# A change to a kernel

A Trainium2 kernel in Tile for eight cores. Each change is traced through the code before it is run; then its result is given, and at the end why.

## The reference

~~~python
import numpy as np
import jax
import jax.numpy as jnp
def _softmax(x, axis=-1):
    return jax.nn.softmax(x, axis=axis)
def _gelu(x):
    return jax.nn.gelu(x, approximate=True)
def _silu(x):
    return jax.nn.silu(x)
def _sigmoid(x):
    return jax.nn.sigmoid(x)
def _layernorm(x, axis=-1, eps=1e-05):
    m = jnp.mean(x, axis=axis, keepdims=True)
    v = jnp.var(x, axis=axis, keepdims=True)
    return (x - m) / jnp.sqrt(v + eps)
def _scatter_add(tgt, idx, src, axis=0):
    return tgt.at[idx].add(src)
def _segment_sum(src, seg, n):
    return jax.ops.segment_sum(src, seg, n)
kernel_name = 'mk_prb_d1_jaxref_r4_a7c8ca'
def setup_float32(seed: int=0):
    np.random.seed(seed)
    _w = jnp.asarray
    def _L0_attn_setup():
        import jax, jax.numpy as jnp
        import numpy as np
        B, T, D_IN, D_PROJ, D_OUT, MEM = (8, 512, 256, 256, 256, 40)
        def _fsmn_memory(p, memory_weights):
            M = memory_weights.shape[0] - 1
            b, t, d = p.shape
            rhs = memory_weights[1:][::-1].T[:, None, :]
            lhs = jnp.pad(p.transpose(0, 2, 1), ((0, 0), (0, 0), (M - 1, 0)))
            band = jax.lax.conv_general_dilated(lhs, rhs, window_strides=(1,), padding='VALID', feature_group_count=d, dimension_numbers=('NCH', 'OIH', 'NCH')).transpose(0, 2, 1)
            cs = jnp.cumsum(p, axis=1)
            band_sum = cs - jnp.pad(cs, ((0, 0), (M, 0), (0, 0)))[:, :t]
            total = cs[:, -1:]
            return band + memory_weights[0] * (total - band_sum)
        key = jax.random.key(0)
        k1, k2, k3, k4 = jax.random.split(key, 4)
        x = jax.random.normal(k1, (B, T, D_IN), dtype=jnp.float32)
        lim1 = np.sqrt(6.0 / (D_IN + D_PROJ))
        lim2 = np.sqrt(6.0 / (D_PROJ + D_OUT))
        limm = np.sqrt(6.0 / (MEM + 1 + D_PROJ))
        W1 = jax.random.uniform(k2, (D_IN, D_PROJ), minval=-lim1, maxval=lim1, dtype=jnp.float32)
        W2 = jax.random.uniform(k3, (D_PROJ, D_OUT), minval=-lim2, maxval=lim2, dtype=jnp.float32)
        mw = jax.random.uniform(k4, (MEM + 1, D_PROJ), minval=-limm, maxval=limm, dtype=jnp.float32)
        mw = mw.at[0].set(0.0)
        bias1 = jnp.ones((D_PROJ,), dtype=jnp.float32)
        bias2 = jnp.ones((D_OUT,), dtype=jnp.float32)
        return {'input_data': x, 'W1': W1, 'bias1': bias1, 'W2': W2, 'bias2': bias2, 'memory_weights': mw}
    _L0_attn_in = _L0_attn_setup()
    def _L0_ffn_setup():
        import jax, jax.numpy as jnp
        import numpy as np
        THRESH_FACTOR = 0.7
        def ternary_quantize(w):
            delta = THRESH_FACTOR * jnp.mean(jnp.abs(w))
            return jnp.where(w > delta, 1.0, jnp.where(w < -delta, -1.0, 0.0)).astype(w.dtype)
        key = jax.random.key(0)
        k1, k2, k3 = jax.random.split(key, 3)
        B, S, D_IN, D_OUT = (8, 1024, 256, 256)
        inp = {'input': jax.random.normal(k1, (B, S, D_IN), dtype=jnp.float32), 'weight': jax.random.normal(k2, (D_OUT, D_IN), dtype=jnp.float32) * (1.0 / np.sqrt(D_IN)), 'alpha': jnp.ones((1,), dtype=jnp.float32), 'bias': jax.random.normal(k3, (D_OUT,), dtype=jnp.float32) * (1.0 / np.sqrt(D_IN))}
        return inp
    _L0_ffn_in = _L0_ffn_setup()
    _d = {'L0_attn_input_data': _L0_attn_in['input_data'], 'L0_attn_W1': _L0_attn_in['W1'], 'L0_attn_bias1': _L0_attn_in['bias1'], 'L0_attn_W2': _L0_attn_in['W2'], 'L0_attn_bias2': _L0_attn_in['bias2'], 'L0_attn_memory_weights': _L0_attn_in['memory_weights'], 'L0_ffn_weight': _L0_ffn_in['weight'], 'L0_ffn_alpha': _L0_ffn_in['alpha'], 'L0_ffn_bias': _L0_ffn_in['bias']}
    _x0 = _d['L0_attn_input_data']
    _d['L0_attn_input_data'] = jax.random.normal(jax.random.fold_in(jax.random.key(0), 1), (2, 2048, 256), dtype=_x0.dtype)
    del _x0
    return _d
def reference_float32(L0_attn_input_data, L0_attn_W1, L0_attn_bias1, L0_attn_W2, L0_attn_bias2, L0_attn_memory_weights, L0_ffn_weight, L0_ffn_alpha, L0_ffn_bias):
    def _L0_attn_ref(input_data, W1, bias1, W2, bias2, memory_weights):
        import jax, jax.numpy as jnp
        import numpy as np
        B, T, D_IN, D_PROJ, D_OUT, MEM = (8, 512, 256, 256, 256, 40)
        def _fsmn_memory(p, memory_weights):
            M = memory_weights.shape[0] - 1
            b, t, d = p.shape
            rhs = memory_weights[1:][::-1].T[:, None, :]
            lhs = jnp.pad(p.transpose(0, 2, 1), ((0, 0), (0, 0), (M - 1, 0)))
            band = jax.lax.conv_general_dilated(lhs, rhs, window_strides=(1,), padding='VALID', feature_group_count=d, dimension_numbers=('NCH', 'OIH', 'NCH')).transpose(0, 2, 1)
            cs = jnp.cumsum(p, axis=1)
            band_sum = cs - jnp.pad(cs, ((0, 0), (M, 0), (0, 0)))[:, :t]
            total = cs[:, -1:]
            return band + memory_weights[0] * (total - band_sum)
        p = jnp.matmul(input_data, W1) + bias1
        p = _fsmn_memory(p, memory_weights)
        return jnp.matmul(p, W2) + bias2
    def _L0_ffn_ref(input, weight, alpha, bias):
        import jax, jax.numpy as jnp
        import numpy as np
        THRESH_FACTOR = 0.7
        def ternary_quantize(w):
            delta = THRESH_FACTOR * jnp.mean(jnp.abs(w))
            return jnp.where(w > delta, 1.0, jnp.where(w < -delta, -1.0, 0.0)).astype(w.dtype)
        w_ternary = ternary_quantize(weight)
        w_eff = w_ternary * alpha
        out = jnp.einsum('bsd,od->bso', input, w_eff) + bias
        return out
    x = L0_attn_input_data
    xn = _layernorm(x, axis=-1)
    x = x + _L0_attn_ref(xn, L0_attn_W1, L0_attn_bias1, L0_attn_W2, L0_attn_bias2, L0_attn_memory_weights) + _L0_ffn_ref(xn, L0_ffn_weight, L0_ffn_alpha, L0_ffn_bias)
    return x
_drawn_inputs = setup_float32
def setup_float32(seed=0):
    import zlib
    import numpy as np
    out = dict(_drawn_inputs(seed))
    spreads = {'L0_attn_bias1': (1.0, 0.6), 'L0_attn_bias2': (1.0, 0.6)}
    factors = {'L0_ffn_bias': 8.0}
    for name, (base, spread) in spreads.items():
        noise = np.random.default_rng([zlib.crc32(name.encode()), seed]).standard_normal(out[name].shape)
        drawn = base * np.exp(spread * noise) if base else spread * noise
        out[name] = jnp.asarray(drawn.astype(out[name].dtype))
    for name, factor in factors.items():
        out[name] = (out[name] * factor).astype(out[name].dtype)
    return out
def setup_inputs():
    return {k: jnp.asarray(v).astype(jnp.bfloat16) for k, v in setup_float32(0).items()}
def reference(**inputs):
    out = reference_float32(**{k: v.astype(jnp.float32) for k, v in inputs.items()})
    return jax.tree.map(lambda v: v.astype(jnp.bfloat16), out)
~~~

## The kernel

This version passes the check below.

~~~python
import ml_dtypes
import numpy as np
import concourse.bass as bass
from concourse import mybir
from concourse.libnrt import (
    PhysicalAddress,
    get_dma_mask_from_physical,
    logical_to_physical_core_id,
)
ET = mybir.EngineType
AF = mybir.ActivationFunctionType
ALU = mybir.AluOpType
BF = mybir.dt.bfloat16
F32 = mybir.dt.float32
TOK = 512
T = 2048
D = 256
N = 128
HALO = 39
S0 = N - HALO
S1 = 256 - 2 * S0
WIN = {
    0: (((4, "h"), (0, "o")), 0, S0),
    1: (((0, "a"), (1, "b")), S0, S1),
    2: (((1, "f"),), S0 + S1, S0),
    3: (((1, "h"), (2, "o")), 256, S0),
    4: (((2, "a"), (3, "b")), 256 + S0, S1),
    5: (((3, "f"),), 256 + S0 + S1, S0),
}
ORDER = (1, 2, 3, 0)
def _tables():
    tau = np.arange(N)
    k = np.arange(64)
    ang = 2 * np.pi * np.outer(tau, k) / N
    F = np.zeros((N, N))
    F[:, :64] = np.cos(ang)
    F[:, 64:] = -np.sin(ang)
    F[:, 64] = (-1.0) ** tau
    t_out = np.arange(HALO, N)
    ango = 2 * np.pi * np.outer(k, t_out) / N
    G = np.zeros((N, S0))
    G[:64] = 2 / N * np.cos(ango)
    G[64:] = -2 / N * np.sin(ango)
    G[0] = 1 / N
    G[64] = ((-1.0) ** t_out) / N
    GS = np.zeros((N, S0))
    GS[1:64] = G[65:]
    GS[65:] = -G[1:64]
    def rows(lo, src):
        t = np.zeros((N, src.shape[1]))
        t[lo : lo + len(src)] = src
        return t
    j = np.arange(40)
    A = np.concatenate([np.cos(2 * np.pi * np.outer(j, k) / N)] * 2, 1)
    B = np.concatenate([-np.sin(2 * np.pi * np.outer(j, k) / N)] * 2, 1)
    A[:, 64] = (-1.0) ** j
    B[:, 0] = 0
    B[:, 64] = 0
    def chan(f):
        return rows(0, np.concatenate([-f.sum(0)[None], f]))
    vec = np.zeros((N, 2))
    vec[0] = (T / 4 - 10, 1)
    vec[1:41, 0] = 0.25
    parts = [
        {"f": F, "id": np.eye(N)},
        {"fa": chan(A), "fb": chan(B), "vec": vec, "a": rows(S0 - HALO, F[: N - S0 + HALO]), "b": rows(0, F[N - S0 + HALO :][:HALO])},
        {"g": G, "gs": GS, "h": rows(S0, F[:HALO]), "o": rows(0, F[HALO:])},
    ]
    rk = np.zeros((8, 10, 2 * N))
    dpad = -F[:HALO].sum(0)
    for r in range(8):
        rk[r, 4 * (r // 4) : 4 * (r // 4) + 4, :N] = 1
        rk[r, 8:10, :N] = 1
        if r % 4 == 0:
            rk[r, 0, N:] = dpad
    bf = ml_dtypes.bfloat16
    where = {}
    tabs = []
    for i, p in enumerate(parts):
        c = 0
        for name, t in p.items():
            where[name] = (i, c, t.shape[1])
            c += t.shape[1]
        tabs.append(np.concatenate(list(p.values()), 1).astype(bf))
    return tabs, where, rk.astype(bf)
def input_shard_spec():
    return {}
def _phys(arm, rank):
    base = arm.logical - arm.logical % 8
    return logical_to_physical_core_id(base + rank, arm.node_id_4, trn_type="TRN2")
def kernel(tc, ins, outs):
    nc = tc.nc
    x = ins["L0_attn_input_data"][:, :, :]
    out = outs[0][:, :, :]
    tabs, where, rk_np = _tables()
    tab_d = [nc.inline_tensor(t, name=f"fsmn_tab{i}") for i, t in enumerate(tabs)]
    rk_d = nc.inline_tensor(rk_np, name="fsmn_rk")
    zero_d = nc.inline_tensor(np.zeros((HALO, D), ml_dtypes.bfloat16), name="fsmn_zero")
    def halves(ap):
        return ap.rearrange("(n p) f -> p n f", p=128)
    with (
        tc.sbuf_pool(name="sbuf", bufs=1) as pool,
        tc.psum_pool(name="pxh", bufs=2) as pxh,
        tc.psum_pool(name="pp", bufs=2) as ppp,
        tc.psum_pool(name="py", bufs=2) as pyp,
        tc.psum_pool(name="pm", bufs=1) as pmp,
        tc.manual_schedule(engines={ET.PE, ET.Activation, ET.DVE, ET.Pool, ET.SP}),
    ):
        xt = pool.tile([128, 5, D], BF, name="xt")
        tab_s = [pool.tile([128, t.shape[1]], BF, name=f"tab{i}") for i, t in enumerate(tabs)]
        wf = pool.tile([128, 2, D], BF, name="wf")
        w1 = pool.tile([128, 2, D], BF, name="w1")
        w2 = pool.tile([128, 2, D], BF, name="w2")
        mwb = pool.tile([128, D], BF, name="mwb")
        b1p = pool.tile([128, D], BF, name="b1p")
        rk = pool.tile([128, 2 * N], BF, name="rk")
        al = pool.tile([128, 1], BF, name="al")
        sall = pool.tile([128, D], BF, name="sall")
        every = pool.tile([128, 8, 4, D], BF, name="every")
        def tab(name, lo=0, n=None):
            i, c, size = where[name]
            return tab_s[i][:, c + lo : c + lo + (n or size)]
        ident = tab("id")
        oneb = pool.tile([128, D], BF, name="oneb")
        nc.vector.memset(oneb[:], 1.0)
        nc.vector.memset(b1p[:], 0.0)
        nc.vector.memset(sall[:], 0.0)
        with tc.collective(
            replica_groups=[list(range(8))], shared_outs=[sall[0:8, :], every[:]], sems=9
        ) as cc:
            eps = pool.tile([128, 1], F32, name="eps")
            nc.vector.memset(eps[:], 1e-5)
            nc.vector.memset(mwb[:], 0.0)
            nc.vector.memset(xt[:, 4, :], 0.0)
            nc.vector.memset(rk[:], 0.0)
            dl = pool.tile([128, 128], F32, name="dl")
            nc.vector.memset(dl[:], 0.7 / (D * D))
            fac = pool.tile([128, 3], BF, name="fac")
            nc.vector.memset(fac[:, 0:1], 2.0)
            nc.vector.memset(fac[:, 1:2], -1.0)
            nc.vector.memset(fac[:, 2:3], 1.0)
            warm = pool.tile([128, 1], F32, name="warm")
            nc.scalar.activation(warm[:], eps[:], AF.Sqrt)
            for arm in tc.SwitchCoreId(engines=[ET.SP], n=256):
                r = arm.logical % 8
                b, base = r // 4, (r % 4) * TOK
                def tiles(lo, hi):
                    return x[b, base + lo * 128 : base + hi * 128, :].rearrange("(n p) f -> p n f", p=128)
                nc.sync.dma_start(out=xt[:, 0:2, :], in_=tiles(0, 2))
                nc.sync.dma_start(out=xt[:, 2:4, :], in_=tiles(2, 4))
                nc.sync.dma_start(out=tab_s[0][:], in_=tab_d[0][:, :])
                nc.sync.dma_start(out=wf[:], in_=halves(ins["L0_ffn_weight"][:, :]))
                nc.sync.dma_start(out=mwb[0:41, :], in_=ins["L0_attn_memory_weights"][:, :])
                nc.sync.dma_start(out=tab_s[1][:], in_=tab_d[1][:, :])
                nc.sync.dma_start(out=w1[:], in_=halves(ins["L0_attn_W1"][:, :]))
                nc.sync.dma_start(out=w2[:], in_=halves(ins["L0_attn_W2"][:, :]))
                nc.sync.dma_start(out=tab_s[2][:], in_=tab_d[2][:, :])
                halo = x[b, base - HALO : base, :] if r % 4 else zero_d[:, :]
                nc.sync.dma_start(out=xt[S0:, 4, :], in_=halo)
                nc.sync.dma_start(out=rk[0:10, :], in_=rk_d[r, :, :])
            nc.gpsimd.dma_start(out=b1p[0:1, :], in_=ins["L0_attn_bias1"][None, :])
            alpha = ins["L0_ffn_alpha"][None, :]
            nc.gpsimd.dma_start(
                out=al[:], in_=bass.AP(tensor=alpha.tensor, offset=alpha.offset, ap=[[0, 128], [1, 1]])
            )
            ms = pmp.tile([128, 8], F32, name="ms", tag="b")
            pf = pmp.tile([128, 2, D], F32, name="pf", tag="a")
            mv = pool.tile([128, 5, 2], F32, name="mv")
            rs = pool.tile([128, 5], F32, name="rs")
            nm = pool.tile([128, 5], F32, name="nm")
            st = [pool.tile([128, 6], F32, name=f"st{t}") for t in range(5)]
            xn = [pool.tile([128, D], BF, name=f"xn{t}") for t in range(5)]
            xs = [pool.tile([128, 2, N], BF, name=f"xs{w}") for w in range(6)]
            z = [pool.tile([128, 2, D], BF, name=f"z{w}") for w in range(6)]
            xnT = pool.tile([128, 2, TOK], BF, name="xnT")
            ys = pool.tile([128, 2, TOK], BF, name="ys")
            ab = pool.tile([128, 2, D], F32, name="ab")
            xh, pw, po, ob, yp = {}, {}, {}, {}, {}
            junk = pyp.tile([128, D], F32, name="junk", tag="y")
            def dummy(n):
                for _ in range(n):
                    nc.tensor.matmul(junk[:], oneb[:, 0:128], oneb[:], start=True, stop=True)
            def bn(t):
                nc.vector.bn_stats(st[t][:], xt[:, t, :])
            def ag(t):
                nc.vector.bn_aggr(mv[:, t, :], st[t][:])
            def sqrt(a, b):
                nc.scalar.activation(rs[:, a:b], mv[:, a:b, 1], AF.Sqrt, bias=eps[:])
            def recip(a, b):
                nc.vector.reciprocal(rs[:, a:b], rs[:, a:b])
            def neg_mean(t):
                nc.vector.scalar_tensor_tensor(
                    nm[:, t : t + 1], mv[:, t, 0:1], -1.0, rs[:, t : t + 1], ALU.mult, ALU.mult
                )
            def norm(t, eng):
                if eng is nc.scalar:
                    nc.scalar.activation(
                        xn[t][:], xt[:, t, :], AF.Identity, bias=nm[:, t : t + 1], scale=rs[:, t : t + 1]
                    )
                else:
                    eng.tensor_scalar(
                        xn[t][:], xt[:, t, :], mv[:, t, 0:1], rs[:, t : t + 1], ALU.subtract, ALU.mult
                    )
            def X(w):
                pieces, _, _ = WIN[w]
                xh[w] = pxh.tile([128, 2, 2, N], F32, name="xh")
                for c in range(2):
                    for i, (tt, name) in enumerate(pieces):
                        nc.tensor.matmul(
                            xh[w][:, 0, c, :],
                            xn[tt][:, c * 128 : (c + 1) * 128],
                            tab(name),
                            start=(i == 0),
                            stop=(i == len(pieces) - 1),
                        )
            def E(w, t):
                for c in range(2):
                    nc.tensor.matmul(
                        xh[w][:, 1, c, :], xn[t][:, c * 128 : (c + 1) * 128], ident, start=True, stop=True
                    )
            def evx(w):
                nc.scalar.activation(xs[w][:], xh[w][:, 0, :, :], AF.Copy)
            def eve(w, t):
                nc.scalar.activation(xnT[:, :, t * 128 : (t + 1) * 128], xh[w][:, 1, :, :], AF.Copy)
            def P(w):
                pw[w] = ppp.tile([128, D], F32, name="pw", tag="pw")
                for c in range(2):
                    nc.tensor.matmul(
                        pw[w][:], xs[w][:, c, :], w1[:, c, :], start=(c == 0), stop=(c == 1 and w > 0)
                    )
                if w == 0:
                    nc.tensor.matmul(pw[w][:], rk[:, N:], b1p[:], start=False, stop=True)
            def Z(w):
                nc.vector.tensor_tensor(
                    z[w][:], pw[w][:, None, :].broadcast_to([128, 2, D]), ab[:], ALU.mult
                )
            def Y(w):
                nj = WIN[w][2]
                yp[w] = pyp.tile([128, 2, S0], F32, name="yp", tag="y")
                for c in range(2):
                    for a, g in enumerate(("g", "gs")):
                        nc.tensor.matmul(
                            yp[w][:, c, 0:nj],
                            z[w][:, a, c * 128 : (c + 1) * 128],
                            tab(g, 0, nj),
                            start=(a == 0),
                            stop=(a == 1),
                        )
            def evy(w):
                _, t0, nj = WIN[w]
                nc.scalar.activation(ys[:, :, t0 : t0 + nj], yp[w][:, :, 0:nj], AF.Copy)
            def out_a(b):
                po[b] = pmp.tile([128, D], F32, name="po", tag="a" if b % 2 else "b")
                tb = slice(b * 128, (b + 1) * 128)
                for c in range(2):
                    nc.tensor.matmul(po[b][:], xnT[:, c, tb], wt[:, c, :], start=(c == 0), stop=False)
            def out_b(b):
                tb = slice(b * 128, (b + 1) * 128)
                for c in range(2):
                    nc.tensor.matmul(po[b][:], ys[:, c, tb], w2[:, c, :], start=False, stop=False)
                nc.tensor.matmul(po[b][:], rk[:, 0:N], sall[:], start=False, stop=True)
            def evo(b):
                ob[b] = every[:, 0, b, :]
                nc.vector.tensor_tensor(ob[b], po[b][:], xt[:, b, :], ALU.add)
            def S(t):
                for c in range(2):
                    nc.tensor.matmul(
                        ms[:, c : c + 1],
                        xn[t][:, c * 128 : (c + 1) * 128],
                        oneb[:, 0:1],
                        start=(t == 1 and c == 0),
                        stop=(t == 3 and c == 1),
                    )
            def R(v, first):
                for c in range(2):
                    nc.tensor.matmul(
                        rr[0:1, :], v[:, c : c + 1], w2[:, c, :], start=(first and c == 0), stop=(not first and c == 1)
                    )
            pd = pyp.tile([128, 8], F32, name="pd", tag="y")
            pt = ppp.tile([128, 2, D], F32, name="pt", tag="pw")
            scol = pool.tile([128, 2], BF, name="scol")
            mwv = pool.tile([128, 6], F32, name="mwv")
            pdv = mwv[:, 2:6].rearrange("p (c k) -> p c k", k=2)
            wq, mw0 = pdv[:, :, 0], pdv[:, :, 1]
            ub = pool.tile([128, 2], BF, name="ub")
            vb = pool.tile([128, 2], BF, name="vb")
            srow = pool.tile([1, D], BF, name="srow")
            sc = pool.tile([128, 4], F32, name="sc")
            wpos = pool.tile([128, 2, D], BF, name="wpos")
            wsum = pool.tile([128, 1], F32, name="wsum")
            wfT = pool.tile([128, 2, D], BF, name="wfT")
            t1 = pool.tile([128, 2, D], BF, name="t1")
            t2 = pool.tile([128, 2, D], BF, name="t2")
            wt = pool.tile([128, 2, D], BF, name="wt")
            dummy(14)
            bn(1)
            bn(0)
            ag(1)
            bn(2)
            ag(0)
            bn(3)
            for ic in range(2):
                for oc in range(2):
                    nc.tensor.matmul(
                        pt[:, ic, oc * 128 : (oc + 1) * 128],
                        wf[:, oc, ic * 128 : (ic + 1) * 128],
                        ident,
                        start=True,
                        stop=True,
                    )
            sqrt(0, 2)
            nc.gpsimd.tensor_scalar(wpos[:], wf[:], 0.0, None, ALU.max)
            nc.gpsimd.dma_start(out=sall[8:9, :], in_=ins["L0_attn_bias2"][None, :])
            nc.gpsimd.dma_start(out=sall[9:10, :], in_=ins["L0_ffn_bias"][None, :])
            ag(2)
            recip(0, 2)
            ag(3)
            neg_mean(0)
            norm(1, nc.vector)
            nc.scalar.activation(wfT[:, 0, :], pt[:, 0, :], AF.Copy)
            sqrt(2, 4)
            norm(0, nc.scalar)
            for k, cf in enumerate(("fa", "fb")):
                nc.tensor.matmul(pf[:, k, :], tab(cf), mwb[:], start=True, stop=True)
            recip(2, 4)
            X(2)
            E(2, 1)
            for c in range(2):
                nc.tensor.matmul(
                    pd[:, 4 + 2 * c : 6 + 2 * c],
                    mwb[:, c * 128 : (c + 1) * 128],
                    tab("vec"),
                    start=True,
                    stop=True,
                )
            for c in range(2):
                nc.tensor.matmul(
                    pd[:, 2 + c : 3 + c], b1p[:, c * 128 : (c + 1) * 128], oneb[:, 0:1], start=True, stop=True
                )
            norm(2, nc.vector)
            norm(3, nc.vector)
            evx(2)
            S(1)
            S(0)
            S(2)
            for i, (src, f) in enumerate(((wf, 1), (wpos, 0))):
                for k in range(4):
                    nc.tensor.matmul(
                        pd[:, 0:1],
                        src[:, k // 2, k % 2 * 128 : (k % 2 + 1) * 128],
                        fac[:, f : f + 1],
                        start=(i == 0 and k == 0),
                        stop=(i == 1 and k == 3),
                    )
            S(3)
            nc.vector.tensor_copy(wsum[:], pd[:, 0:1])
            nc.vector.tensor_copy(sc[:, 2:3], al[:])
            nc.vector.tensor_scalar(sc[:, 3:4], al[:], -1.0, None, ALU.mult)
            nc.vector.tensor_copy(mwv[:], pd[:, 2:8])
            nc.vector.tensor_copy(scol[:], ms[:, 0:2])
            nc.vector.tensor_tensor(ub[:], wq, mwv[:, 0:2], ALU.mult)
            nc.tensor.matmul(pd[:, 1:2], dl[:], wsum[:], start=True, stop=True)
            P(2)
            for c in range(2):
                for k in range(2):
                    nc.tensor.matmul(
                        ms[:, 2 + c : 3 + c],
                        w1[:, k, c * 128 : (c + 1) * 128],
                        scol[:, k : k + 1],
                        start=(k == 0),
                        stop=(k == 1),
                    )
            nc.scalar.activation(ab[:], pf[:], AF.Copy)
            nc.vector.tensor_copy(sc[:, 0:1], pd[:, 1:2])
            nc.vector.tensor_scalar(sc[:, 1:2], pd[:, 1:2], -1.0, None, ALU.mult)
            nc.vector.tensor_tensor(vb[:], ms[:, 2:4], mw0, ALU.mult)
            X(1)
            rr = pmp.tile([128, D], F32, name="rr", tag="a")
            R(ub, True)
            R(vb, False)
            nc.scalar.activation(wfT[:, 1, :], pt[:, 1, :], AF.Copy)
            eve(2, 1)
            evx(1)
            Z(2)
            P(1)
            nc.scalar.activation(srow[:], rr[0:1, :], AF.Copy)
            inc = cc.remote_dma_broadcast_einops(
                sall[0:8, :], srow[:], remote_sem=cc.sems[0], repeat="R p f -> S (R p) f"
            )
            cc.wait_inc(cc.sems[0], inc, acquire=[sall[0:8, :]])
            nc.vector.tensor_scalar(t1[:], wfT[:], sc[:, 0:1], sc[:, 2:3], ALU.is_gt, ALU.mult)
            nc.vector.tensor_scalar(t2[:], wfT[:], sc[:, 1:2], sc[:, 3:4], ALU.is_lt, ALU.mult)
            nc.gpsimd.tensor_tensor(wt[:], t1[:], t2[:], ALU.add)
            Z(1)
            X(3)
            E(1, 0)
            E(3, 2)
            Y(2)
            evx(3)
            evy(2)
            eve(1, 0)
            P(3)
            Z(3)
            X(4)
            E(4, 3)
            Y(1)
            evy(1)
            evx(4)
            bn(4)
            out_a(1)
            P(4)
            out_b(1)
            ag(4)
            eve(3, 2)
            sqrt(4, 5)
            Z(4)
            evo(1)
            recip(4, 5)
            X(5)
            evx(5)
            Y(3)
            evy(3)
            norm(4, nc.vector)
            out_a(2)
            P(5)
            eve(4, 3)
            Z(5)
            Y(4)
            evy(4)
            X(0)
            evx(0)
            out_b(2)
            P(0)
            evo(2)
            Z(0)
            out_a(3)
            Y(5)
            evy(5)
            out_b(3)
            evo(3)
            out_a(0)
            Y(0)
            evy(0)
            out_b(0)
            evo(0)
            orows = out.rearrange("a t f -> (a t) f").rearrange("(r t) f -> t r f", r=8)
            for arm in tc.SwitchCoreId(engines=[ET.Pool, ET.SP], n=256):
                r = arm.logical % 8
                dst = _phys(arm, 0)
                if r:
                    mask = get_dma_mask_from_physical(_phys(arm, r), dst)
                    for b in ORDER:
                        cc.remote_dma(
                            every[:, r, b, :],
                            ob[b],
                            remote_sem=cc.sems[1 + 2 * b + (r >= 4)],
                            pid=PhysicalAddress.from_phys(dst).pnc,
                            routing_id=arm.pa.rid,
                            dma_engine_mask=mask,
                        )
                else:
                    cc.wait_entry_barrier(synchronizes=[every[:, 1:8]])
                    for b in ORDER:
                        t0 = b * 128
                        for far, (lo, hi) in enumerate(((0, 4), (4, 8))):
                            n = sum(
                                bin(get_dma_mask_from_physical(_phys(arm, s), dst)).count("1")
                                for s in range(max(lo, 1), hi)
                            )
                            cc.wait_inc(cc.sems[1 + 2 * b + far], n, acquire=[every[:, lo:hi, b, :]])
                            nc.sync.dma_start(out=orows[t0 : t0 + 128, lo:hi, :], in_=every[:, lo:hi, b, :])
~~~

## The check

Each version is built for the chip and then run in the instruction-level simulator with its race detector on. The run must end, and the outputs must be finite and agree with the reference within bounds. A version can fail by a data race, a semaphore race, a deadlock, NaN or inf, wrong values, a read of memory that it has not written, or a refusal by the build. The simulator fills memory that was never written with NaN and refuses most reads of bytes that still belong to an earlier tile. Tile gives a tile its slot at its first write; tiles of one tag take their slots in the order in which the code first writes them, while other ready work may be reordered; a deadlock over slots is found when the kernel is built.

## Change 1, to the kernel above

~~~diff
--- before.py
+++ after.py
@@ -135,10 +135,11 @@
             nc.vector.memset(rk[:], 0.0)
             dl = pool.tile([128, 128], F32, name="dl")
             nc.vector.memset(dl[:], 0.7 / (D * D))
-            fac = pool.tile([128, 3], BF, name="fac")
+            fac = pool.tile([128, 4], BF, name="fac")
             nc.vector.memset(fac[:, 0:1], 2.0)
-            nc.vector.memset(fac[:, 1:2], -1.0)
-            nc.vector.memset(fac[:, 2:3], 1.0)
+            nc.vector.memset(fac[:, 1:2], -2.0)
+            nc.vector.memset(fac[:, 2:3], -1.0)
+            nc.vector.memset(fac[:, 3:4], 1.0)
             warm = pool.tile([128, 1], F32, name="warm")
             nc.scalar.activation(warm[:], eps[:], AF.Sqrt)
             for arm in tc.SwitchCoreId(engines=[ET.SP], n=256):
@@ -221,7 +222,9 @@
             def evx(w):
                 nc.scalar.activation(xs[w][:], xh[w][:, 0, :, :], AF.Copy)
             def eve(w, t):
-                nc.scalar.activation(xnT[:, :, t * 128 : (t + 1) * 128], xh[w][:, 1, :, :], AF.Copy)
+                nc.scalar.activation(
+                    xnT[:, :, t * 128 : (t + 1) * 128], xh[w][:, 1, :, :], AF.Identity, scale=nal[:]
+                )
             def P(w):
                 pw[w] = ppp.tile([128, D], F32, name="pw", tag="pw")
                 for c in range(2):
@@ -276,7 +279,8 @@
                     nc.tensor.matmul(
                         rr[0:1, :], v[:, c : c + 1], w2[:, c, :], start=(first and c == 0), stop=(not first and c == 1)
                     )
-            pd = pyp.tile([128, 8], F32, name="pd", tag="y")
+            pd = pyp.tile([128, 6], F32, name="pd", tag="y")
+            pq = pyp.tile([128, 4], F32, name="pq", tag="y")
             pt = ppp.tile([128, 2, D], F32, name="pt", tag="pw")
             scol = pool.tile([128, 2], BF, name="scol")
             mwv = pool.tile([128, 6], F32, name="mwv")
@@ -285,12 +289,12 @@
             ub = pool.tile([128, 2], BF, name="ub")
             vb = pool.tile([128, 2], BF, name="vb")
             srow = pool.tile([1, D], BF, name="srow")
-            sc = pool.tile([128, 4], F32, name="sc")
+            sc = pool.tile([128, 2], F32, name="sc")
+            nal = pool.tile([128, 1], F32, name="nal")
             wpos = pool.tile([128, 2, D], BF, name="wpos")
-            wsum = pool.tile([128, 1], F32, name="wsum")
+            wsum = pool.tile([128, 2], F32, name="wsum")
             wfT = pool.tile([128, 2, D], BF, name="wfT")
             t1 = pool.tile([128, 2, D], BF, name="t1")
-            t2 = pool.tile([128, 2, D], BF, name="t2")
             wt = pool.tile([128, 2, D], BF, name="wt")
             dummy(14)
             bn(1)
@@ -317,17 +321,16 @@
             ag(3)
             neg_mean(0)
             norm(1, nc.vector)
-            nc.scalar.activation(wfT[:, 0, :], pt[:, 0, :], AF.Copy)
             sqrt(2, 4)
             norm(0, nc.scalar)
-            for k, cf in enumerate(("fa", "fb")):
-                nc.tensor.matmul(pf[:, k, :], tab(cf), mwb[:], start=True, stop=True)
+            nc.tensor.matmul(pf[:, 0, :], tab("fa"), mwb[:], start=True, stop=True)
             recip(2, 4)
             X(2)
             E(2, 1)
+            S(1)
             for c in range(2):
                 nc.tensor.matmul(
-                    pd[:, 4 + 2 * c : 6 + 2 * c],
+                    pd[:, 2 + 2 * c : 4 + 2 * c],
                     mwb[:, c * 128 : (c + 1) * 128],
                     tab("vec"),
                     start=True,
@@ -335,32 +338,31 @@
                 )
             for c in range(2):
                 nc.tensor.matmul(
-                    pd[:, 2 + c : 3 + c], b1p[:, c * 128 : (c + 1) * 128], oneb[:, 0:1], start=True, stop=True
+                    pd[:, c : c + 1], b1p[:, c * 128 : (c + 1) * 128], oneb[:, 0:1], start=True, stop=True
                 )
             norm(2, nc.vector)
             norm(3, nc.vector)
             evx(2)
-            S(1)
+            for i, (src, f) in enumerate(((wf, 1), (wpos, 0))):
+                for k in range(4):
+                    nc.tensor.matmul(
+                        pq[:, 0:2],
+                        src[:, k // 2, k % 2 * 128 : (k % 2 + 1) * 128],
+                        fac[:, 2 * f : 2 * f + 2],
+                        start=(i == 0 and k == 0),
+                        stop=(i == 1 and k == 3),
+                    )
             S(0)
             S(2)
-            for i, (src, f) in enumerate(((wf, 1), (wpos, 0))):
-                for k in range(4):
-                    nc.tensor.matmul(
-                        pd[:, 0:1],
-                        src[:, k // 2, k % 2 * 128 : (k % 2 + 1) * 128],
-                        fac[:, f : f + 1],
-                        start=(i == 0 and k == 0),
-                        stop=(i == 1 and k == 3),
-                    )
             S(3)
-            nc.vector.tensor_copy(wsum[:], pd[:, 0:1])
-            nc.vector.tensor_copy(sc[:, 2:3], al[:])
-            nc.vector.tensor_scalar(sc[:, 3:4], al[:], -1.0, None, ALU.mult)
-            nc.vector.tensor_copy(mwv[:], pd[:, 2:8])
+            nc.tensor.matmul(pf[:, 1, :], tab("fb"), mwb[:], start=True, stop=True)
+            nc.scalar.activation(ab[:], pf[:], AF.Copy)
+            nc.vector.tensor_copy(mwv[:], pd[:])
+            nc.vector.tensor_copy(wsum[:], pq[:, 0:2])
             nc.vector.tensor_copy(scol[:], ms[:, 0:2])
             nc.vector.tensor_tensor(ub[:], wq, mwv[:, 0:2], ALU.mult)
-            nc.tensor.matmul(pd[:, 1:2], dl[:], wsum[:], start=True, stop=True)
-            P(2)
+            nc.vector.tensor_scalar(nal[:], al[:], -1.0, None, ALU.mult)
+            X(1)
             for c in range(2):
                 for k in range(2):
                     nc.tensor.matmul(
@@ -370,64 +372,62 @@
                         start=(k == 0),
                         stop=(k == 1),
                     )
-            nc.scalar.activation(ab[:], pf[:], AF.Copy)
-            nc.vector.tensor_copy(sc[:, 0:1], pd[:, 1:2])
-            nc.vector.tensor_scalar(sc[:, 1:2], pd[:, 1:2], -1.0, None, ALU.mult)
+            P(2)
             nc.vector.tensor_tensor(vb[:], ms[:, 2:4], mw0, ALU.mult)
-            X(1)
+            nc.tensor.matmul(pq[:, 2:4], dl[:], wsum[:], start=True, stop=True)
             rr = pmp.tile([128, D], F32, name="rr", tag="a")
             R(ub, True)
             R(vb, False)
-            nc.scalar.activation(wfT[:, 1, :], pt[:, 1, :], AF.Copy)
-            eve(2, 1)
             evx(1)
+            nc.scalar.activation(wfT[:], pt[:], AF.Copy)
             Z(2)
+            nc.vector.tensor_copy(sc[:], pq[:, 2:4])
             P(1)
             nc.scalar.activation(srow[:], rr[0:1, :], AF.Copy)
             inc = cc.remote_dma_broadcast_einops(
                 sall[0:8, :], srow[:], remote_sem=cc.sems[0], repeat="R p f -> S (R p) f"
             )
             cc.wait_inc(cc.sems[0], inc, acquire=[sall[0:8, :]])
-            nc.vector.tensor_scalar(t1[:], wfT[:], sc[:, 0:1], sc[:, 2:3], ALU.is_gt, ALU.mult)
-            nc.vector.tensor_scalar(t2[:], wfT[:], sc[:, 1:2], sc[:, 3:4], ALU.is_lt, ALU.mult)
-            nc.gpsimd.tensor_tensor(wt[:], t1[:], t2[:], ALU.add)
+            nc.vector.tensor_scalar(t1[:], wfT[:], sc[:, 0:1], None, ALU.is_gt)
             Z(1)
+            nc.vector.scalar_tensor_tensor(wt[:], wfT[:], sc[:, 1:2], t1[:], ALU.is_lt, ALU.subtract)
+            eve(2, 1)
+            E(1, 0)
+            Y(2)
+            eve(1, 0)
             X(3)
-            E(1, 0)
             E(3, 2)
-            Y(2)
+            X(4)
             evx(3)
             evy(2)
-            eve(1, 0)
-            P(3)
-            Z(3)
-            X(4)
-            E(4, 3)
             Y(1)
             evy(1)
             evx(4)
+            P(3)
+            Z(3)
+            out_a(1)
+            eve(3, 2)
+            out_b(1)
+            P(4)
+            evo(1)
             bn(4)
-            out_a(1)
-            P(4)
-            out_b(1)
+            Z(4)
             ag(4)
-            eve(3, 2)
             sqrt(4, 5)
-            Z(4)
-            evo(1)
-            recip(4, 5)
+            E(4, 3)
             X(5)
             evx(5)
             Y(3)
             evy(3)
-            norm(4, nc.vector)
+            recip(4, 5)
             out_a(2)
             P(5)
+            norm(4, nc.vector)
             eve(4, 3)
             Z(5)
             Y(4)
+            X(0)
             evy(4)
-            X(0)
             evx(0)
             out_b(2)
             P(0)
~~~

### Trace

1. The hunks in order.
 - `fac` grows to [128,4], holding 2, -2, -1, 1.
 - `eve` changes from Copy to Identity with `scale=nal[:]`.
 - `pd` shrinks to 6 columns, and `pq` [128,4] joins tag "y".
 - `sc` becomes [128,2], `wsum` [128,2], `nal` is new, and `t2` goes.
 - The early `wfT[:, 0]` copy goes, and the `pf` matmul for "fb" moves later.
 - `S(1)` moves earlier, and the `pd` columns shift down by 2.
 - The weight sum goes to `pq[:, 0:2]`, and `ab` moves up.
 - The `mwv`, `wsum` and `scol` copies are reordered. `X(1)` moves before `P(2)`, and `dl` writes `pq[:, 2:4]`.
 - There is one `wfT` copy from `pt`. `wt` comes from one DVE instruction instead of Pool.
 - The window loop is reordered: E(1,0), Y(2), X(3), X(4), P(3), out(1), P(4), E(4,3), X(5), norm(4), X(0).

2. Threshold arithmetic. With `f=1` (wf) the moving operand is `fac[:, 2:4]` = (-1, 1). With `f=0` (wpos) it is `fac[:, 0:2]` = (2, -2). Column 0 is 2·Σmax(w,0) − Σw = Σ|w|, and column 1 is its negation. `dl` holds 0.7/(D·D), so `pq[:, 2:4]` = (δ, −δ), and `sc` copies both columns. `sc[:, 2:4]` has no remaining reader.

3. Sign of the ternary product. `t1` = (w > δ), and `wt` = (w < −δ) − `t1`, which is −1 for large w and +1 for small w, the negated ternary. `xnT` now holds −α·xn. The product in `out_a` is therefore α·xn·ternary. Does another reader use `xnT` unscaled? Only `out_a` reads it. All four blocks get the scale, through eve(2,1), eve(1,0), eve(3,2) and eve(4,3). With α = 1 the bf16 values change in sign only.

4. Operands of the new instructions. `nal` is F32 [128,1], written by DVE from `al` before the first `eve`. The Trainium skill's ScalarE page allows a per-partition pointer scale. The default bias was already accepted for `nc.scalar.activation(warm[:], eps[:], AF.Sqrt)`. The `scalar_tensor_tensor` inputs `wfT` and `t1` are both SBUF tiles from partition 0, as is the pointer `sc[:, 1:2]`, so no quadrants differ. `wt` holds only −1, 0 and 1, exact in bf16.

5. `pd` columns. `pd[:, c]` holds the bias1 columns and `pd[:, 2+2c:4+2c]` the vec pair. `mwv` copies all 6, so `mwv[:, 0:2]` is bias and `mwv[:, 2:6]` is (wq, mw0) per chunk. That matches `pdv`, which the diff leaves alone. Columns 0..5 are all written.

6. Tag "y", 2 slots, in first-write order: junk, pd, pq, yp2, yp1, yp3, yp4 and so on. pq takes junk's slot, and junk's last accessor is a dummy matmul far earlier on PE. yp2 needs pd free, which follows the `mwv` copy. Could yp1 wait on something behind it? It needs pq free, whose last reader is the `sc` copy. DVE reaches that after Z(2), which needs P(2) and `ab`, and PE issues P(2) and `pq[:, 2:4]` before Y(2). Y(3) needs evy(2) and Y(4) needs evy(1); both precede on ACT.

7. Accumulation bits. A start clears the bits of the whole bank on the 32-partition quadrants that its output touches. The eight-matmul `pq` group is contiguous, and the later start on `pq[:, 2:4]` comes after it is complete. In `ms`, S(1) c=0 starts; c=1 finds clear bits and overwrites; S(0), S(2) and S(3) add. The matmuls placed between S(1) and S(0) write pd and pq, which are other banks. `ms[:, 2:4]` starts after S(3), and its `scol` operand orders it after the DVE read. `pf[:, 1]` starts later in pf's bank, but `pf[:, 0]` is a finished single matmul and keeps its data.

8. Tags "a" and "b". Tag "a" runs pf, rr, po1, po3. rr waits for the `ab` activation, which needs only the two pf matmuls. po1 waits for `srow`, which precedes eve(2,1) on ACT. po3 waits for evo(1). Tag "b" runs ms, po2, po0: po2 needs the `vb` read, and po0 needs evo(2). None points backward.

9. Tag "pw". pt takes one slot and pw2 the other. P(1) can take pt's slot, which the single `wfT` activation frees. On ACT that stands after evx(1), which needs only X(1), issued earlier on PE. P(3) needs Z(2), P(4) needs Z(1), P(5) needs Z(3), and P(0) needs Z(4). DVE runs Z(2), sc, t1, Z(1), wt, Z(3), evo(1), bn(4), Z(4). Z(1) needs P(1), which PE issues well before P(4).

10. `xh` slots. The order is xh2, xh1, xh3, xh4, xh5, xh0.
 - X(3) needs eve(2,1), which needs E(2,1) and `nal`.
 - X(4) needs eve(1,0). E(1,0) now stands before X(3) on PE, and eve(1,0) before evx(3) on ACT.
 - X(5) needs eve(3,2), which ACT issues after evx(4); X(4) is earlier on PE.
 - X(0) needs a slot, which evx(5) frees on ACT ahead of eve(4,3). Is E(4,3) issued before it? Yes, before X(5). ACT reaches eve(4,3) after evx(5) and evy(3), whose producers X(5) and Y(3) also precede X(0) on PE.
 
 E(4,3) writes a bank that evx(4) reads; both access tile `xh[4]`, and Tile orders same-bank accesses of one tensor.

11. Cross-engine loop through evo(1). DVE waits at evo(1) for out_b(1). That needs evy(2), evy(1), wt, sall and xnT block 1; all but sall are produced ahead of sqrt(4,5) on ACT or ahead of evo(1) on DVE, and the `srow` that this core broadcasts into sall is ahead of sqrt(4,5) on ACT. The sum over block 1 (tokens 128..255) needs windows 1 (89..166) and 2 (167..255). sqrt(4,5) then waits for ag(4), and recip(4,5) waits for the square root. evx(5) and evy(3) follow on ACT, and no work that ag(4) needs stands behind them. norm(4) precedes X(0)'s read of xn[4], and Z(5) follows it on DVE with P(5) already issued. Block 2 (256..383) needs windows 3 and 4, and out_b(2) comes after Y(4).

12. The exchange. `srow`, the broadcast and its `cc.wait_inc` keep their order and count; `acquire=[sall[0:8, :]]` still guards the matmul on `sall`. Moving `wt` to DVE removes a Pool instruction after that wait, but its inputs t1, wfT and sc never came from the exchange. Which engine performs the wait is not visible; DVE, PE and ACT work before out_b(1) feeds nothing backward into it. The final stores are unchanged.

13. Weighing. Values, columns, slots and queue orders all close. The riskiest new access is pq sharing tag "y", followed by the late E(4,3) under the xh rotation. They are closed by `nc.vector.tensor_copy(sc[:], pq[:, 2:4])` ahead of Z(1), and by E(4,3) standing before X(5) and X(0). Some risk remains in the operand order of the subtract, since only `(in0 op0 scalar) op1 in1` gives the needed sign. The forecast is that the version passes.

Verdict before the run: it passes the check (chance of passing: 88 in 100).

### Result

The version passed the check.

## Why change 1 passed

A near version gave wrong values:

~~~text
AssertionError: relative error 3.838860e-01 > 2e-2
assert 0.38388600908286824 < 0.02
~~~

From that version to this one:

~~~diff
--- before.py
+++ after.py
@@ -138,6 +138,6 @@
             fac = pool.tile([128, 4], BF, name="fac")
             nc.vector.memset(fac[:, 0:1], 2.0)
-            nc.vector.memset(fac[:, 1:2], -1.0)
-            nc.vector.memset(fac[:, 2:3], -2.0)
+            nc.vector.memset(fac[:, 1:2], -2.0)
+            nc.vector.memset(fac[:, 2:3], -1.0)
             nc.vector.memset(fac[:, 3:4], 1.0)
             warm = pool.tile([128, 1], F32, name="warm")
@@ -357,5 +357,5 @@
             S(3)
             nc.tensor.matmul(pf[:, 1, :], tab("fb"), mwb[:], start=True, stop=True)
-            nc.scalar.activation(wfT[:], pt[:], AF.Copy)
+            nc.scalar.activation(ab[:], pf[:], AF.Copy)
             nc.vector.tensor_copy(mwv[:], pd[:])
             nc.vector.tensor_copy(wsum[:], pq[:, 0:2])
@@ -363,4 +363,5 @@
             nc.vector.tensor_tensor(ub[:], wq, mwv[:, 0:2], ALU.mult)
             nc.vector.tensor_scalar(nal[:], al[:], -1.0, None, ALU.mult)
+            X(1)
             for c in range(2):
                 for k in range(2):
@@ -373,6 +374,4 @@
                     )
             P(2)
-            X(1)
-            nc.scalar.activation(ab[:], pf[:], AF.Copy)
             nc.vector.tensor_tensor(vb[:], ms[:, 2:4], mw0, ALU.mult)
             nc.tensor.matmul(pq[:, 2:4], dl[:], wsum[:], start=True, stop=True)
@@ -381,8 +380,8 @@
             R(vb, False)
             evx(1)
+            nc.scalar.activation(wfT[:], pt[:], AF.Copy)
             Z(2)
             nc.vector.tensor_copy(sc[:], pq[:, 2:4])
             P(1)
-            eve(2, 1)
             nc.scalar.activation(srow[:], rr[0:1, :], AF.Copy)
             inc = cc.remote_dma_broadcast_einops(
@@ -393,26 +392,27 @@
             Z(1)
             nc.vector.scalar_tensor_tensor(wt[:], wfT[:], sc[:, 1:2], t1[:], ALU.is_lt, ALU.subtract)
+            eve(2, 1)
+            E(1, 0)
+            Y(2)
+            eve(1, 0)
             X(3)
             E(3, 2)
-            E(1, 0)
-            Y(2)
+            X(4)
             evx(3)
-            eve(1, 0)
             evy(2)
+            Y(1)
+            evy(1)
+            evx(4)
             P(3)
-            X(4)
-            Y(1)
-            evx(4)
-            evy(1)
-            P(4)
             Z(3)
             out_a(1)
             eve(3, 2)
+            out_b(1)
+            P(4)
+            evo(1)
             bn(4)
-            out_b(1)
+            Z(4)
             ag(4)
             sqrt(4, 5)
-            evo(1)
-            Z(4)
             E(4, 3)
             X(5)
@@ -421,6 +421,6 @@
             evy(3)
             recip(4, 5)
+            out_a(2)
             P(5)
-            out_a(2)
             norm(4, nc.vector)
             eve(4, 3)
~~~

The place most easily broken is the one pass that makes both thresholds. `fac[:, 2 * f : 2 * f + 2]` gives `wf` columns 2 and 3, and `wpos` columns 0 and 1. With 2, -2, -1, 1, `pq[:, 0]` sums to 2Σmax(w,0) − Σw = Σ|w|, and `pq[:, 1]` to its negative. `dl` then turns them into δ and −δ for `is_gt` and `is_lt`.

The near version set `fac[:, 1:2]` to -1.0 and `fac[:, 2:3]` to -2.0. Its `wf` pair was (-2, 1) and its `wpos` pair (2, -1). With N the sum of |w| over the negative weights, the columns were 2N and −N. For weights drawn symmetric about zero, 2N is close to Σ|w|, so the upper threshold was nearly right, while the lower was about −δ/2. Weights between −δ and −δ/2 became −1 instead of 0.

For normal weights that is roughly a tenth of them, against about 58% that are properly nonzero. The likely error is then near 0.4 of the output, in line with the message's 0.3839 (an estimate, not run). The deciding rule is the arithmetic of the code and reference. The other lines that differ move instructions and leave their operands alone; only the two `fac` lines change a computed value.

The negated ternary from `ALU.is_lt, ALU.subtract` cancels against `scale=nal[:]`, whose value is −α.

On a chip. No chip run of this version is shown, and a pass in the simulator leaves that open.

The trace in hindsight. The forecast was right. Step 2 decided it: its pairs (-1, 1) and (2, -2) recount to Σ|w| and −Σ|w|, the point on which the near version failed. Steps 6 to 8 recount correctly for tags "y", "a" and "b".

Step 12 is right that a Pool instruction written after the `cc.wait_inc` call is gone, but it treats that call as a wait that some engine performs. By default `cc.wait_inc` executes nothing and holds no engine, so the Pool instruction was never held by that call. Later accesses to `sall[0:8, :]` on this core wait, here the matmul in `out_b`. That also answers its "Which engine performs the wait is not visible".

The doubt in step 13 about operand order is settled by the correct values: `(in0 op0 scalar) op1 in1` holds. The default bias with `AF.Identity` in step 4, inferred from the `warm` call, was accepted too.

To carry over. When one-column coefficient vectors are packed into a pair selected by `2 * f : 2 * f + 2`, write out each slice that the matmul reads and sum every output column by hand; an interleaving slip can leave one column nearly right for symmetric weights.
